# A change to a kernel

A Trainium2 kernel in Tile for eight cores. Each change is traced through the code before it is run; then its result is given, and at the end why.

## The inputs

From the reference program:

~~~python
kernel_name = 'mk_seq_postln_d1_jaxref_r8_83b021'
~~~

The reference program's inputs, by name, type and shape, before any split over the cores:

~~~text
L0_attn_embeddings: bfloat16 [8, 512, 128]
L0_attn_W_Q: bfloat16 [128, 128]
L0_attn_W_K: bfloat16 [128, 128]
L0_attn_W_V: bfloat16 [128, 128]
L0_ffn_gate_w: bfloat16 [128, 8]
L0_ffn_gate_b: bfloat16 [8]
L0_ffn_w1: bfloat16 [8, 128, 512]
L0_ffn_b1: bfloat16 [8, 512]
L0_ffn_w2: bfloat16 [8, 512, 128]
L0_ffn_b2: bfloat16 [8, 128]
L0_ffn_ln_g: bfloat16 [128]
L0_ffn_ln_b: bfloat16 [128]
~~~

## The kernel

This version passes the check below.

~~~python
import concourse.bass as bass
import concourse.tile as tile
from concourse import mybir
from concourse.libnrt import (
    PhysicalAddress,
    get_dma_mask_from_physical,
    logical_to_physical_core_id,
)
F32 = mybir.dt.float32
BF16 = mybir.dt.bfloat16
ALU = mybir.AluOpType
ACT = mybir.ActivationFunctionType
AX = mybir.AxisListType
ET = mybir.EngineType
NEG = -1.0e30
EPS = 1e-5
TEMP = 0.9
def input_shard_spec():
    return {"L0_attn_embeddings": (("core_a", "core_b", "hbm"), None, None)}
def _bcast(ap, parts):
    a = ap.unsqueeze(0)
    return a.broadcast_to([parts, *a.shape[1:]])
def kernel(tc, ins, outs):
    nc = tc.nc
    V, S, T, G = nc.vector, nc.scalar, nc.tensor, nc.gpsimd
    emb = ins["L0_attn_embeddings"]
    out = outs[0]
    scale = 1.0 / float(128.0) ** 0.5
    with (
        tc.sbuf_pool(name="const", bufs=1) as cp,
        tc.sbuf_pool(name="work", bufs=4) as wk,
        tc.sbuf_pool(name="hid", bufs=3) as hp,
        tc.psum_pool(name="ps", bufs=1) as ps,
    ):
        def big():
            return ps.tile([128, 2, 512], F32, name="big", bufs=2)
        def bank():
            return ps.tile([128, 512], F32, name="bank", bufs=4)
        def bankh():
            return ps.tile([128, 1024], BF16, name="bank", bufs=4)
        x_sb = cp.tile([128, 4, 128], BF16, name="x_sb")
        nc.sync.dma_start(out=x_sb[:], in_=emb[0].rearrange("(c p) d -> p c d", p=128))
        wq = cp.tile([128, 128], BF16, name="wq")
        wk_ = cp.tile([128, 128], BF16, name="wk")
        wva = cp.tile([128, 144], BF16, name="wva")
        gw = cp.tile([128, 8], BF16, name="gw")
        gb = cp.tile([1, 8], BF16, name="gb")
        nc.scalar.dma_start(out=wq[:], in_=ins["L0_attn_W_Q"][:, :])
        nc.scalar.dma_start(out=wk_[:], in_=ins["L0_attn_W_K"][:, :])
        nc.sync.dma_start(out=wva[:, 0:128], in_=ins["L0_attn_W_V"][:, :])
        nc.sync.dma_start(out=gw[:], in_=ins["L0_ffn_gate_w"][:, :])
        ident = cp.tile([128, 128], BF16, name="ident")
        V.memset(ident[:], 0.0)
        G.affine_select(out=ident[:], in_=ident[:], compare_op=ALU.not_equal, fill=1.0,
                        base=0, pattern=[[-1, 128]], channel_multiplier=1)
        maskq = cp.tile([128, 128], BF16, name="maskq")
        V.memset(maskq[:], 0.0)
        G.affine_select(out=maskq[:], in_=maskq[:], compare_op=ALU.is_ge, fill=NEG,
                        base=0, pattern=[[-1, 128]], channel_multiplier=1)
        maskk = cp.tile([128, 128], BF16, name="maskk")
        V.memset(maskk[:], 0.0)
        G.affine_select(out=maskk[:], in_=maskk[:], compare_op=ALU.is_ge, fill=NEG,
                        base=0, pattern=[[1, 128]], channel_multiplier=-1)
        negones = cp.tile([128, 128], BF16, name="negones")
        V.memset(negones[:], -1.0)
        ones = cp.tile([128, 128], BF16, name="ones")
        V.memset(ones[:], 1.0)
        mhalf = cp.tile([128, 1], F32, name="mhalf")
        V.memset(mhalf[:], -0.5)
        va = cp.tile([128, 4, 137], BF16, name="va")
        V.memset(va[:, :, 136:137], 1.0)
        x1t = cp.tile([128, 4, 128], BF16, name="x1t")
        V.memset(x1t[:, :, 0:1], 1.0)
        a0 = cp.tile([128, 128], BF16, name="a0")
        sel = cp.tile([8, 8, 128], BF16, name="sel")
        V.memset(sel[:], 0.0)
        G.tensor_copy(a0[:], ident[:])
        G.tensor_scalar(a0[0:1, :], ident[0:1, :], -1.0, None, ALU.add)
        G.tensor_copy(sel[:, :, 0], ident[0:8, 0:8])
        tieb = cp.tile([128, 8], F32, name="tieb")
        for e in range(8):
            G.memset(tieb[:, e:e + 1], -1e-6 * e)
        gath = [cp.tile([128, 7, 128], BF16, name=f"gath{c}") for c in range(4)]
        groups = [list(range(8))]
        with tc.collective(replica_groups=groups, shared_outs=[g[:] for g in gath], sems=4) as cc:
            recv = cc.sems
            b1 = cp.tile([8, 512], BF16, name="b1")
            w1 = cp.tile([128, 8, 512], BF16, name="w1")
            w1p = cp.tile([128, 8, 512], BF16, name="w1p")
            w2 = cp.tile([128, 8, 4, 128], BF16, name="w2")
            b2 = cp.tile([8, 128], BF16, name="b2")
            lng = cp.tile([128, 128], BF16, name="lng")
            lnb = cp.tile([128, 128], BF16, name="lnb")
            w1d = ins["L0_ffn_w1"]
            w2d = ins["L0_ffn_w2"]
            nc.scalar.dma_start(out=gb[:], in_=ins["L0_ffn_gate_b"][:].unsqueeze(0))
            nc.scalar.dma_start(out=b1[:], in_=ins["L0_ffn_b1"][:, :])
            for h in range(4):
                es = slice(2 * h, 2 * h + 2)
                nc.sync.dma_start(out=w1[:, es], in_=w1d[es].rearrange("e d f -> d e f"))
                nc.sync.dma_start(out=w2[:, es], in_=w2d[es].rearrange("e (p q) d -> p e q d", q=4))
            G.dma_start(out=b2[:], in_=ins["L0_ffn_b2"][:, :])
            G.dma_start(out=lnb[:], in_=_bcast(ins["L0_ffn_ln_b"][:], 128))
            G.dma_start(out=lng[:], in_=_bcast(ins["L0_ffn_ln_g"][:], 128))
            xt_ps = bankh()
            for c in range(4):
                T.transpose(xt_ps[:, c * 128:(c + 1) * 128], x_sb[:, c, :], ident[:])
            xt = cp.tile([128, 512], BF16, name="xt")
            V.tensor_copy(xt[:, 0:256], xt_ps[:, 0:256])
            S.copy(xt[:, 256:512], xt_ps[:, 256:512])
            q_ps = bank()
            k_ps = bank()
            T.matmul(q_ps[:], wq[:], xt[:])
            T.matmul(k_ps[:], wk_[:], xt[:])
            qt = cp.tile([128, 512], BF16, name="qt")
            kt = cp.tile([128, 512], BF16, name="kt")
            S.copy(qt[:], q_ps[:])
            V.tensor_copy(kt[:], k_ps[:])
            wvt_ps = bankh()
            T.transpose(wvt_ps[:, 0:128], wva[:, 0:128], ident[:])
            wvt = cp.tile([128, 128], BF16, name="wvt")
            S.copy(wvt[:], wvt_ps[:, 0:128])
            sm_ps = bank()
            T.matmul(sm_ps[:, 0:8], wvt[:], gw[:])
            T.matmul(sm_ps[:, 8:16], ones[:], gw[:])
            T.matmul(sm_ps[:, 16:24], ones[0:1, :], gb[:])
            S.copy(wva[:, 128:136], sm_ps[:, 0:8])
            S.copy(wva[:, 136:144], gw[:])
            csgb = cp.tile([128, 16], F32, name="csgb")
            S.copy(csgb[:, 0:8], sm_ps[:, 8:16])
            V.tensor_tensor(csgb[:, 8:16], sm_ps[:, 16:24], tieb[:], ALU.add)
            xe = cp.tile([128, 4, 136], F32, name="xe")
            G.tensor_copy(xe[:, :, 0:128], x_sb[:])
            for a in range(2):
                v_ps = bank()
                for b in range(2):
                    c = 2 * a + b
                    T.matmul(v_ps[:, b * 144:b * 144 + 144], xt[:, c * 128:(c + 1) * 128], wva[:])
                v3 = v_ps[:, 0:288].rearrange("p (b n) -> p b n", b=2)
                S.copy(va[:, 2 * a:2 * a + 2, 0:136], v3[:, :, 0:136])
                V.tensor_copy(xe[:, 2 * a:2 * a + 2, 128:136], v3[:, :, 136:144])
            y = cp.tile([128, 4, 136], F32, name="y")
            mv = cp.tile([128, 4, 2], F32, name="mv")
            rstd = cp.tile([128, 4], F32, name="rstd")
            x1T = cp.tile([128, 4, 128], BF16, name="x1T")
            logit = cp.tile([128, 4, 8], F32, name="logit")
            m8 = cp.tile([128, 4, 8], F32, name="m8")
            p = cp.tile([128, 4, 8], F32, name="p")
            acc = cp.tile([128, 4, 128], F32, name="acc")
            xb = cp.tile([128, 4, 128], F32, name="xb")
            pts = []
            for i in range(4):
                n = (i + 1) * 128
                qi = qt[:, i * 128:(i + 1) * 128]
                s_ps = big()
                T.matmul(s_ps[:, 0, 0:n], qi, kt[:, 0:n], start=True, stop=False)
                T.matmul(s_ps[:, 0, n - 128:n], ident[:], maskq[:], start=False, stop=True)
                m = wk.tile([128, 1], F32, name="m")
                V.reduce_max(m[:], s_ps[:, 0, 0:n], axis=AX.X)
                dg = wk.tile([128, 128], BF16, name="dg")
                V.tensor_scalar(dg[:], ident[:], m[:], None, ALU.mult)
                st = s_ps[:, 1, 0:n]
                for j in range(i + 1):
                    T.matmul(st[:, j * 128:(j + 1) * 128], kt[:, j * 128:(j + 1) * 128], qi, start=True, stop=False)
                    if j == i:
                        T.matmul(st[:, j * 128:(j + 1) * 128], ident[:], maskk[:], start=False, stop=False)
                    T.matmul(st[:, j * 128:(j + 1) * 128], negones[:], dg[:], start=False, stop=True)
                pt = wk.tile([128, 512], BF16, name="pt")
                S.activation(pt[:, 0:n], st, ACT.Exp, scale=scale)
                pts.append(pt)
            def attend(i):
                pt = pts[i]
                o_ps = bank()
                for j in range(i + 1):
                    T.matmul(o_ps[:, 0:137], pt[:, j * 128:(j + 1) * 128], va[:, j, :],
                             start=(j == 0), stop=(j == i))
                r = wk.tile([128, 1], F32, name="r")
                V.reciprocal(r[:], o_ps[:, 136:137])
                V.scalar_tensor_tensor(y[:, i, :], o_ps[:, 0:136], r[:], xe[:, i, :], ALU.mult, ALU.add)
                bs = wk.tile([128, 6], F32, name="bs")
                V.bn_stats(bs[:], y[:, i, 0:128])
                V.bn_aggr(mv[:, i, :], bs[:])
                ve = wk.tile([128, 1], F32, name="ve")
                V.tensor_scalar(ve[:], mv[:, i, 1:2], EPS, None, ALU.add)
                G.tensor_tensor(rstd[:, i:i + 1], ve[:], mhalf[:], ALU.pow)
                V.tensor_scalar(x1t[:, i, 1:128], y[:, i, 1:128], mv[:, i, 0:1], rstd[:, i:i + 1],
                                ALU.subtract, ALU.mult)
                tp = bankh()
                T.transpose(tp[:, 0:128], x1t[:, i, :], ident[:])
                S.copy(x1T[:, i, :], tp[:, 0:128])
            def gate(i):
                t0 = wk.tile([128, 8], F32, name="t0")
                V.scalar_tensor_tensor(t0[:], csgb[:, 0:8], mv[:, i, 0:1], y[:, i, 128:136], ALU.mult, ALU.subtract,
                                       reverse1=True)
                V.scalar_tensor_tensor(logit[:, i, :], t0[:], rstd[:, i:i + 1], csgb[:, 8:16], ALU.mult, ALU.add)
                V.max(m8[:, i, :], logit[:, i, :])
                nb = wk.tile([128, 1], F32, name="nb")
                V.tensor_scalar(nb[:], m8[:, i, 0:1], m8[:, i, 1:2], -0.5 / TEMP, ALU.add, ALU.mult)
                th = wk.tile([128, 8], F32, name="th")
                S.activation(th[:], logit[:, i, :], ACT.Tanh, bias=nb[:], scale=1.0 / TEMP)
                G.tensor_scalar(th[:], th[:], 0.5, 0.5, ALU.mult, ALU.add)
                V.scalar_tensor_tensor(p[:, i, :], logit[:, i, :], m8[:, i, 1:2], th[:], ALU.is_ge, ALU.mult)
                pb = wk.tile([128, 8], BF16, name="pb")
                G.tensor_copy(pb[:], p[:, i, :])
                tp = bankh()
                T.transpose(tp[0:8, 0:128], pb[:], ident[:])
                pT = wk.tile([8, 128], BF16, name="pT")
                S.copy(pT[:], tp[0:8, 0:128])
                bp = bank()
                T.matmul(bp[:, 0:128], pT[:], b2[:])
                S.copy(acc[:, i, :], bp[:, 0:128])
                G.tensor_scalar(xb[:, i, :], y[:, i, 0:128], mv[:, i, 0:1], rstd[:, i:i + 1], ALU.subtract, ALU.mult)
                G.tensor_tensor(xb[:, i, :], xb[:, i, :], lnb[:], ALU.add)
            def prep(e):
                wp = bank()
                T.matmul(wp[:], a0[:], w1[:, e, :], start=True, stop=False)
                T.matmul(wp[:], sel[:, e, :], b1[:], start=False, stop=True)
                S.copy(w1p[:, e, :], wp[:])
            w1q = w1p[:].rearrange("d e (p q) -> d e q p", q=4)
            def ffn(i):
                for a in range(4):
                    h_ps = big()
                    for b in range(2):
                        for f in range(4):
                            T.matmul(h_ps[:, b, f * 128:(f + 1) * 128], w1q[:, 2 * a + b, f, :], x1T[:, i, :])
                    h = hp.tile([128, 2, 512], BF16, name="h")
                    S.activation(h[:], h_ps[:], ACT.Gelu)
                    y_ps = bank()
                    for b in range(2):
                        e = 2 * a + b
                        for f in range(4):
                            T.matmul(y_ps[:, b * 128:(b + 1) * 128], h[:, b, f * 128:(f + 1) * 128], w2[:, e, f, :],
                                     start=(f == 0), stop=(f == 3))
                    for b in range(2):
                        e = 2 * a + b
                        V.scalar_tensor_tensor(acc[:, i, :], y_ps[:, b * 128:(b + 1) * 128], p[:, i, e:e + 1],
                                               acc[:, i, :], ALU.mult, ALU.add)
            def stats(src):
                bs = wk.tile([128, 6], F32, name="bs")
                V.bn_stats(bs[:], src)
                mv2 = wk.tile([128, 2], F32, name="mv2")
                V.bn_aggr(mv2[:], bs[:])
                ve = wk.tile([128, 1], F32, name="ve")
                V.tensor_scalar(ve[:], mv2[:, 1:2], EPS, None, ALU.add)
                rs2 = wk.tile([128, 1], F32, name="rs2")
                G.tensor_tensor(rs2[:], ve[:], mhalf[:], ALU.pow)
                return mv2, rs2
            def finish(i):
                t = wk.tile([128, 128], F32, name="t")
                mv2, rs2 = stats(acc[:, i, :])
                V.scalar_tensor_tensor(t[:], acc[:, i, :], mv2[:, 0:1], lng[:], ALU.subtract, ALU.mult)
                V.scalar_tensor_tensor(t[:], t[:], rs2[:], xb[:, i, :], ALU.mult, ALU.add)
                mv3, rs3 = stats(t[:])
                res = wk.tile([128, 128], BF16, name="res")
                V.tensor_scalar(res[:], t[:], mv3[:, 0:1], rs3[:], ALU.subtract, ALU.mult)
                ts = slice(i * 128, (i + 1) * 128)
                for arm in tc.SwitchCoreId([ET.Pool, ET.SP], n=256):
                    rank = arm.logical % 8
                    base = arm.logical - rank
                    if rank:
                        dst = logical_to_physical_core_id(base, arm.node_id_4)
                        pa = PhysicalAddress.from_phys(dst, node_id=arm.node_id_4)
                        cc.remote_dma(
                            gath[i][:, rank - 1], res[:], remote_sem=recv[i], pid=pa.pnc, routing_id=pa.rid,
                            dma_engine_mask=get_dma_mask_from_physical(arm.pa.phys, dst),
                        )
                    else:
                        cc.wait_entry_barrier(synchronizes=[gath[i][:]])
                        nc.sync.dma_start(out=out[0, ts], in_=res[:])
                        inc = sum(
                            get_dma_mask_from_physical(
                                logical_to_physical_core_id(base + k, arm.node_id_4), arm.pa.phys
                            ).bit_count()
                            for k in range(1, 8)
                        )
                        cc.wait_inc(recv[i], inc, acquire=[gath[i][:]])
                        nc.sync.dma_start(out=out[1:8, ts].rearrange("r p d -> p r d"), in_=gath[i][:])
            attend(0)
            gate(0)
            for e in range(4):
                prep(e)
            attend(1)
            for e in range(4, 8):
                prep(e)
            attend(2)
            attend(3)
            ffn(0)
            for i in range(1, 4):
                gate(i)
                finish(i - 1)
                ffn(i)
            finish(3)
~~~

## The check

Each version is built for the chip and then run in the instruction-level simulator with its race detector on. The run must end, and the outputs must be finite and agree with the reference within bounds. A version can fail by a data race, a semaphore race, a deadlock, NaN or inf, wrong values, a read of memory that it has not written, or a refusal by the build. The simulator fills memory that was never written with NaN and refuses most reads of bytes that still belong to an earlier tile. Tile gives a tile its slot at its first write; tiles of one tag take their slots in the order in which the code first writes them, while other ready work may be reordered; a deadlock over slots is found when the kernel is built.

## Change 1, to the kernel above

~~~diff
--- before.py
+++ after.py
@@ -32,12 +32,14 @@
         tc.sbuf_pool(name="hid", bufs=3) as hp,
         tc.psum_pool(name="ps", bufs=1) as ps,
     ):
-        def big():
-            return ps.tile([128, 2, 512], F32, name="big", bufs=2)
-        def bank():
-            return ps.tile([128, 512], F32, name="bank", bufs=4)
-        def bankh():
-            return ps.tile([128, 1024], BF16, name="bank", bufs=4)
+        def hbank():
+            return ps.tile([128, 512], F32, name="hb", bufs=4)
+        def ybank():
+            return ps.tile([128, 512], F32, name="yb", bufs=2)
+        def mbank():
+            return ps.tile([128, 512], F32, name="mb", bufs=2)
+        def mbankh():
+            return ps.tile([128, 1024], BF16, name="mb", bufs=2)
         x_sb = cp.tile([128, 4, 128], BF16, name="x_sb")
         nc.sync.dma_start(out=x_sb[:], in_=emb[0].rearrange("(c p) d -> p c d", p=128))
         wq = cp.tile([128, 128], BF16, name="wq")
@@ -45,14 +47,37 @@
         wva = cp.tile([128, 144], BF16, name="wva")
         gw = cp.tile([128, 8], BF16, name="gw")
         gb = cp.tile([1, 8], BF16, name="gb")
-        nc.scalar.dma_start(out=wq[:], in_=ins["L0_attn_W_Q"][:, :])
-        nc.scalar.dma_start(out=wk_[:], in_=ins["L0_attn_W_K"][:, :])
+        b1 = cp.tile([8, 512], BF16, name="b1")
+        w1 = cp.tile([128, 8, 512], BF16, name="w1")
+        w2 = cp.tile([128, 8, 4, 128], BF16, name="w2")
+        b2 = cp.tile([16, 2, 128], BF16, name="b2")
+        lng = cp.tile([128, 128], BF16, name="lng")
+        lnb = cp.tile([128, 128], BF16, name="lnb")
+        w1d = ins["L0_ffn_w1"]
+        w2d = ins["L0_ffn_w2"]
+        nc.sync.dma_start(out=wq[:], in_=ins["L0_attn_W_Q"][:, :])
+        nc.sync.dma_start(out=wk_[:], in_=ins["L0_attn_W_K"][:, :])
         nc.sync.dma_start(out=wva[:, 0:128], in_=ins["L0_attn_W_V"][:, :])
         nc.sync.dma_start(out=gw[:], in_=ins["L0_ffn_gate_w"][:, :])
+        nc.sync.dma_start(out=gb[:], in_=ins["L0_ffn_gate_b"][:].unsqueeze(0))
+        nc.sync.dma_start(out=b1[:], in_=ins["L0_ffn_b1"][:, :])
+        for h in range(4):
+            es = slice(2 * h, 2 * h + 2)
+            nc.sync.dma_start(out=w1[:, es], in_=w1d[es].rearrange("e d f -> d e f"))
+            nc.sync.dma_start(out=w2[:, es], in_=w2d[es].rearrange("e (p q) d -> p e q d", q=4))
+        negones = cp.tile([128, 128], BF16, name="negones")
+        V.memset(negones[:], -1.0)
+        dummy = cp.tile([128, 1], F32, name="dummy")
+        V.memset(dummy[:], 0.0)
+        S.activation(dummy[:], dummy[:], ACT.Exp)
         ident = cp.tile([128, 128], BF16, name="ident")
         V.memset(ident[:], 0.0)
         G.affine_select(out=ident[:], in_=ident[:], compare_op=ALU.not_equal, fill=1.0,
                         base=0, pattern=[[-1, 128]], channel_multiplier=1)
+        wide = negones[:].unsqueeze(1).broadcast_to([128, 4, 128])
+        for k in range(5):
+            warm = hbank()
+            T.matmul(warm[:].rearrange("p (a b) -> p a b", a=4), negones[:], wide)
         maskq = cp.tile([128, 128], BF16, name="maskq")
         V.memset(maskq[:], 0.0)
         G.affine_select(out=maskq[:], in_=maskq[:], compare_op=ALU.is_ge, fill=NEG,
@@ -61,189 +86,184 @@
         V.memset(maskk[:], 0.0)
         G.affine_select(out=maskk[:], in_=maskk[:], compare_op=ALU.is_ge, fill=NEG,
                         base=0, pattern=[[1, 128]], channel_multiplier=-1)
-        negones = cp.tile([128, 128], BF16, name="negones")
-        V.memset(negones[:], -1.0)
         ones = cp.tile([128, 128], BF16, name="ones")
         V.memset(ones[:], 1.0)
         mhalf = cp.tile([128, 1], F32, name="mhalf")
         V.memset(mhalf[:], -0.5)
         va = cp.tile([128, 4, 137], BF16, name="va")
         V.memset(va[:, :, 136:137], 1.0)
-        x1t = cp.tile([128, 4, 128], BF16, name="x1t")
-        V.memset(x1t[:, :, 0:1], 1.0)
-        a0 = cp.tile([128, 128], BF16, name="a0")
-        sel = cp.tile([8, 8, 128], BF16, name="sel")
-        V.memset(sel[:], 0.0)
-        G.tensor_copy(a0[:], ident[:])
-        G.tensor_scalar(a0[0:1, :], ident[0:1, :], -1.0, None, ALU.add)
-        G.tensor_copy(sel[:, :, 0], ident[0:8, 0:8])
         tieb = cp.tile([128, 8], F32, name="tieb")
         for e in range(8):
-            G.memset(tieb[:, e:e + 1], -1e-6 * e)
+            V.memset(tieb[:, e:e + 1], -1e-6 * e)
+        V.memset(b2[:], 0.0)
         gath = [cp.tile([128, 7, 128], BF16, name=f"gath{c}") for c in range(4)]
         groups = [list(range(8))]
         with tc.collective(replica_groups=groups, shared_outs=[g[:] for g in gath], sems=4) as cc:
             recv = cc.sems
-            b1 = cp.tile([8, 512], BF16, name="b1")
-            w1 = cp.tile([128, 8, 512], BF16, name="w1")
-            w1p = cp.tile([128, 8, 512], BF16, name="w1p")
-            w2 = cp.tile([128, 8, 4, 128], BF16, name="w2")
-            b2 = cp.tile([8, 128], BF16, name="b2")
-            lng = cp.tile([128, 128], BF16, name="lng")
-            lnb = cp.tile([128, 128], BF16, name="lnb")
-            w1d = ins["L0_ffn_w1"]
-            w2d = ins["L0_ffn_w2"]
-            nc.scalar.dma_start(out=gb[:], in_=ins["L0_ffn_gate_b"][:].unsqueeze(0))
-            nc.scalar.dma_start(out=b1[:], in_=ins["L0_ffn_b1"][:, :])
-            for h in range(4):
-                es = slice(2 * h, 2 * h + 2)
-                nc.sync.dma_start(out=w1[:, es], in_=w1d[es].rearrange("e d f -> d e f"))
-                nc.sync.dma_start(out=w2[:, es], in_=w2d[es].rearrange("e (p q) d -> p e q d", q=4))
-            G.dma_start(out=b2[:], in_=ins["L0_ffn_b2"][:, :])
-            G.dma_start(out=lnb[:], in_=_bcast(ins["L0_ffn_ln_b"][:], 128))
-            G.dma_start(out=lng[:], in_=_bcast(ins["L0_ffn_ln_g"][:], 128))
-            xt_ps = bankh()
+            xt_ps = mbankh()
             for c in range(4):
                 T.transpose(xt_ps[:, c * 128:(c + 1) * 128], x_sb[:, c, :], ident[:])
             xt = cp.tile([128, 512], BF16, name="xt")
             V.tensor_copy(xt[:, 0:256], xt_ps[:, 0:256])
             S.copy(xt[:, 256:512], xt_ps[:, 256:512])
-            q_ps = bank()
-            k_ps = bank()
+            q_ps = hbank()
+            k_ps = hbank()
             T.matmul(q_ps[:], wq[:], xt[:])
             T.matmul(k_ps[:], wk_[:], xt[:])
             qt = cp.tile([128, 512], BF16, name="qt")
             kt = cp.tile([128, 512], BF16, name="kt")
             S.copy(qt[:], q_ps[:])
-            V.tensor_copy(kt[:], k_ps[:])
-            wvt_ps = bankh()
+            V.tensor_copy(kt[:, 0:256], k_ps[:, 0:256])
+            S.copy(kt[:, 256:512], k_ps[:, 256:512])
+            xe = cp.tile([128, 4, 136], F32, name="xe")
+            sps = {}
+            pts = []
+            ms = []
+            def scores(i):
+                n = (i + 1) * 128
+                qi = qt[:, i * 128:(i + 1) * 128]
+                s_ps = ybank()
+                T.matmul(s_ps[:, 0:n], qi, kt[:, 0:n], start=True, stop=False)
+                T.matmul(s_ps[:, n - 128:n], ident[:], maskq[:], start=False, stop=True)
+                m = wk.tile([128, 1], F32, name="m")
+                V.reduce_max(m[:], s_ps[:, 0:n], axis=AX.X)
+                ms.append(m)
+            def probs(i):
+                n = (i + 1) * 128
+                qi = qt[:, i * 128:(i + 1) * 128]
+                dg = wk.tile([128, 128], BF16, name="dg")
+                S.activation(dg[:], ident[:], ACT.Copy, scale=ms[i][:])
+                st = hbank()
+                for j in range(i + 1):
+                    sj = st[:, j * 128:(j + 1) * 128]
+                    T.matmul(sj, kt[:, j * 128:(j + 1) * 128], qi, start=True, stop=False)
+                    if j == i:
+                        T.matmul(sj, ident[:], maskk[:], start=False, stop=False)
+                    T.matmul(sj, negones[:], dg[:], start=False, stop=True)
+                pt = wk.tile([128, 512], BF16, name="pt")
+                S.activation(pt[:, 0:n], st[:, 0:n], ACT.Exp, scale=scale)
+                pts.append(pt)
+            scores(0)
+            scores(1)
+            probs(0)
+            wvt_ps = mbankh()
             T.transpose(wvt_ps[:, 0:128], wva[:, 0:128], ident[:])
             wvt = cp.tile([128, 128], BF16, name="wvt")
             S.copy(wvt[:], wvt_ps[:, 0:128])
-            sm_ps = bank()
+            sm_ps = mbank()
             T.matmul(sm_ps[:, 0:8], wvt[:], gw[:])
             T.matmul(sm_ps[:, 8:16], ones[:], gw[:])
             T.matmul(sm_ps[:, 16:24], ones[0:1, :], gb[:])
             S.copy(wva[:, 128:136], sm_ps[:, 0:8])
-            S.copy(wva[:, 136:144], gw[:])
+            G.tensor_copy(wva[:, 136:144], gw[:])
             csgb = cp.tile([128, 16], F32, name="csgb")
             S.copy(csgb[:, 0:8], sm_ps[:, 8:16])
             V.tensor_tensor(csgb[:, 8:16], sm_ps[:, 16:24], tieb[:], ALU.add)
-            xe = cp.tile([128, 4, 136], F32, name="xe")
             G.tensor_copy(xe[:, :, 0:128], x_sb[:])
             for a in range(2):
-                v_ps = bank()
+                v_ps = hbank()
                 for b in range(2):
                     c = 2 * a + b
                     T.matmul(v_ps[:, b * 144:b * 144 + 144], xt[:, c * 128:(c + 1) * 128], wva[:])
                 v3 = v_ps[:, 0:288].rearrange("p (b n) -> p b n", b=2)
                 S.copy(va[:, 2 * a:2 * a + 2, 0:136], v3[:, :, 0:136])
                 V.tensor_copy(xe[:, 2 * a:2 * a + 2, 128:136], v3[:, :, 136:144])
+            b1_ps = mbankh()
+            b1v = b1[:].rearrange("e (p q) -> e q p", q=4)
+            for q in range(4):
+                T.transpose(b1_ps[:, q * 8:(q + 1) * 8], b1v[:, q, :], ident[0:8, 0:8])
+            b1t = cp.tile([128, 32], F32, name="b1t")
+            V.tensor_copy(b1t[:], b1_ps[:, 0:32])
             y = cp.tile([128, 4, 136], F32, name="y")
             mv = cp.tile([128, 4, 2], F32, name="mv")
             rstd = cp.tile([128, 4], F32, name="rstd")
-            x1T = cp.tile([128, 4, 128], BF16, name="x1T")
+            x1T = cp.tile([128, 512], BF16, name="x1T")
             logit = cp.tile([128, 4, 8], F32, name="logit")
             m8 = cp.tile([128, 4, 8], F32, name="m8")
             p = cp.tile([128, 4, 8], F32, name="p")
             acc = cp.tile([128, 4, 128], F32, name="acc")
             xb = cp.tile([128, 4, 128], F32, name="xb")
-            pts = []
-            for i in range(4):
-                n = (i + 1) * 128
-                qi = qt[:, i * 128:(i + 1) * 128]
-                s_ps = big()
-                T.matmul(s_ps[:, 0, 0:n], qi, kt[:, 0:n], start=True, stop=False)
-                T.matmul(s_ps[:, 0, n - 128:n], ident[:], maskq[:], start=False, stop=True)
-                m = wk.tile([128, 1], F32, name="m")
-                V.reduce_max(m[:], s_ps[:, 0, 0:n], axis=AX.X)
-                dg = wk.tile([128, 128], BF16, name="dg")
-                V.tensor_scalar(dg[:], ident[:], m[:], None, ALU.mult)
-                st = s_ps[:, 1, 0:n]
-                for j in range(i + 1):
-                    T.matmul(st[:, j * 128:(j + 1) * 128], kt[:, j * 128:(j + 1) * 128], qi, start=True, stop=False)
-                    if j == i:
-                        T.matmul(st[:, j * 128:(j + 1) * 128], ident[:], maskk[:], start=False, stop=False)
-                    T.matmul(st[:, j * 128:(j + 1) * 128], negones[:], dg[:], start=False, stop=True)
-                pt = wk.tile([128, 512], BF16, name="pt")
-                S.activation(pt[:, 0:n], st, ACT.Exp, scale=scale)
-                pts.append(pt)
+            def rsqrt(dst, var):
+                G.scalar_tensor_tensor(dst, var, EPS, mhalf[:], ALU.add, ALU.pow)
             def attend(i):
                 pt = pts[i]
-                o_ps = bank()
+                o_ps = mbank()
                 for j in range(i + 1):
                     T.matmul(o_ps[:, 0:137], pt[:, j * 128:(j + 1) * 128], va[:, j, :],
                              start=(j == 0), stop=(j == i))
-                r = wk.tile([128, 1], F32, name="r")
-                V.reciprocal(r[:], o_ps[:, 136:137])
-                V.scalar_tensor_tensor(y[:, i, :], o_ps[:, 0:136], r[:], xe[:, i, :], ALU.mult, ALU.add)
+                V.scalar_tensor_tensor(y[:, i, :], o_ps[:, 0:136], o_ps[:, 136:137], xe[:, i, :],
+                                       ALU.divide, ALU.add)
                 bs = wk.tile([128, 6], F32, name="bs")
                 V.bn_stats(bs[:], y[:, i, 0:128])
                 V.bn_aggr(mv[:, i, :], bs[:])
-                ve = wk.tile([128, 1], F32, name="ve")
-                V.tensor_scalar(ve[:], mv[:, i, 1:2], EPS, None, ALU.add)
-                G.tensor_tensor(rstd[:, i:i + 1], ve[:], mhalf[:], ALU.pow)
-                V.tensor_scalar(x1t[:, i, 1:128], y[:, i, 1:128], mv[:, i, 0:1], rstd[:, i:i + 1],
+                rsqrt(rstd[:, i:i + 1], mv[:, i, 1:2])
+                x1b = wk.tile([128, 128], BF16, name="x1b")
+                V.tensor_scalar(x1b[:], y[:, i, 0:128], mv[:, i, 0:1], rstd[:, i:i + 1],
                                 ALU.subtract, ALU.mult)
-                tp = bankh()
-                T.transpose(tp[:, 0:128], x1t[:, i, :], ident[:])
-                S.copy(x1T[:, i, :], tp[:, 0:128])
-            def gate(i):
-                t0 = wk.tile([128, 8], F32, name="t0")
-                V.scalar_tensor_tensor(t0[:], csgb[:, 0:8], mv[:, i, 0:1], y[:, i, 128:136], ALU.mult, ALU.subtract,
-                                       reverse1=True)
-                V.scalar_tensor_tensor(logit[:, i, :], t0[:], rstd[:, i:i + 1], csgb[:, 8:16], ALU.mult, ALU.add)
-                V.max(m8[:, i, :], logit[:, i, :])
-                nb = wk.tile([128, 1], F32, name="nb")
-                V.tensor_scalar(nb[:], m8[:, i, 0:1], m8[:, i, 1:2], -0.5 / TEMP, ALU.add, ALU.mult)
-                th = wk.tile([128, 8], F32, name="th")
-                S.activation(th[:], logit[:, i, :], ACT.Tanh, bias=nb[:], scale=1.0 / TEMP)
+                tp = mbankh()
+                T.transpose(tp[:, 0:128], x1b[:], ident[:])
+                S.copy(x1T[:, i * 128:(i + 1) * 128], tp[:, 0:128])
+            def gate(a):
+                t2 = slice(2 * a, 2 * a + 2)
+                sh = [128, 2, 8]
+                cs = csgb[:, 0:8].unsqueeze(1).broadcast_to(sh)
+                gbb = csgb[:, 8:16].unsqueeze(1).broadcast_to(sh)
+                lg = logit[:, t2, :]
+                V.tensor_tensor(lg, cs, mv[:, t2, 0:1].broadcast_to(sh), ALU.mult)
+                V.tensor_tensor(lg, y[:, t2, 128:136], lg, ALU.subtract)
+                V.tensor_tensor(lg, lg, rstd[:, t2].unsqueeze(2).broadcast_to(sh), ALU.mult)
+                V.tensor_tensor(lg, lg, gbb, ALU.add)
+                for i in (2 * a, 2 * a + 1):
+                    V.max(m8[:, i, :], logit[:, i, :])
+                nb = wk.tile([128, 2], F32, name="nb")
+                V.tensor_tensor(nb[:], m8[:, t2, 0], m8[:, t2, 1], ALU.add)
+                z = wk.tile(sh, F32, name="z")
+                V.scalar_tensor_tensor(z[:], lg, 2.0, nb[:].unsqueeze(2).broadcast_to(sh), ALU.mult, ALU.subtract)
+                th = wk.tile(sh, F32, name="th")
+                S.activation(th[:], z[:], ACT.Tanh, scale=0.5 / TEMP)
                 G.tensor_scalar(th[:], th[:], 0.5, 0.5, ALU.mult, ALU.add)
-                V.scalar_tensor_tensor(p[:, i, :], logit[:, i, :], m8[:, i, 1:2], th[:], ALU.is_ge, ALU.mult)
-                pb = wk.tile([128, 8], BF16, name="pb")
-                G.tensor_copy(pb[:], p[:, i, :])
-                tp = bankh()
-                T.transpose(tp[0:8, 0:128], pb[:], ident[:])
-                pT = wk.tile([8, 128], BF16, name="pT")
-                S.copy(pT[:], tp[0:8, 0:128])
-                bp = bank()
-                T.matmul(bp[:, 0:128], pT[:], b2[:])
-                S.copy(acc[:, i, :], bp[:, 0:128])
+                kp = wk.tile(sh, F32, name="kp")
+                V.tensor_tensor(kp[:], lg, m8[:, t2, 1:2].broadcast_to(sh), ALU.is_ge)
+                V.tensor_tensor(p[:, t2, :], kp[:], th[:], ALU.mult)
+                pb = wk.tile([128, 16], BF16, name="pb")
+                G.tensor_copy(pb[:].rearrange("p (a e) -> p a e", a=2), p[:, t2, :])
+                tp = mbankh()
+                T.transpose(tp[0:16, 0:128], pb[:], ident[:])
+                pT = wk.tile([16, 128], BF16, name="pT")
+                S.copy(pT[:], tp[0:16, 0:128])
+                bp = mbank()
+                T.matmul(bp[:, 0:256], pT[:], b2[:].rearrange("k a d -> k (a d)"))
+                S.copy(acc[:, t2, :], bp[:, 0:256].rearrange("p (a d) -> p a d", a=2))
+            def resid(i):
                 G.tensor_scalar(xb[:, i, :], y[:, i, 0:128], mv[:, i, 0:1], rstd[:, i:i + 1], ALU.subtract, ALU.mult)
                 G.tensor_tensor(xb[:, i, :], xb[:, i, :], lnb[:], ALU.add)
-            def prep(e):
-                wp = bank()
-                T.matmul(wp[:], a0[:], w1[:, e, :], start=True, stop=False)
-                T.matmul(wp[:], sel[:, e, :], b1[:], start=False, stop=True)
-                S.copy(w1p[:, e, :], wp[:])
-            w1q = w1p[:].rearrange("d e (p q) -> d e q p", q=4)
-            def ffn(i):
-                for a in range(4):
-                    h_ps = big()
-                    for b in range(2):
-                        for f in range(4):
-                            T.matmul(h_ps[:, b, f * 128:(f + 1) * 128], w1q[:, 2 * a + b, f, :], x1T[:, i, :])
-                    h = hp.tile([128, 2, 512], BF16, name="h")
-                    S.activation(h[:], h_ps[:], ACT.Gelu)
-                    y_ps = bank()
-                    for b in range(2):
-                        e = 2 * a + b
-                        for f in range(4):
-                            T.matmul(y_ps[:, b * 128:(b + 1) * 128], h[:, b, f * 128:(f + 1) * 128], w2[:, e, f, :],
-                                     start=(f == 0), stop=(f == 3))
-                    for b in range(2):
-                        e = 2 * a + b
-                        V.scalar_tensor_tensor(acc[:, i, :], y_ps[:, b * 128:(b + 1) * 128], p[:, i, e:e + 1],
-                                               acc[:, i, :], ALU.mult, ALU.add)
+            w1q = w1[:].rearrange("d e (p q) -> d e q p", q=4)
+            def ffn1(e, t0, nt, hs):
+                n = nt * 128
+                per = 512 // n
+                for k in range(4 // per):
+                    h_ps = hbank()
+                    for j in range(per):
+                        q = k * per + j
+                        T.matmul(h_ps[:, j * n:(j + 1) * n], w1q[:, e, q, :], x1T[:, t0 * 128:t0 * 128 + n])
+                        S.activation(hs[:, q, 0:n], h_ps[:, j * n:(j + 1) * n], ACT.Gelu,
+                                     bias=b1t[:, q * 8 + e:q * 8 + e + 1])
+            def ffn2(e, t0, nt, hs):
+                y_ps = ybank()
+                for t in range(nt):
+                    yt = y_ps[:, t * 128:(t + 1) * 128]
+                    for q in range(4):
+                        T.matmul(yt, hs[:, q, t * 128:(t + 1) * 128], w2[:, e, q, :],
+                                 start=(q == 0), stop=(q == 3))
+                    i = t0 + t
+                    V.scalar_tensor_tensor(acc[:, i, :], yt, p[:, i, e:e + 1], acc[:, i, :], ALU.mult, ALU.add)
             def stats(src):
                 bs = wk.tile([128, 6], F32, name="bs")
                 V.bn_stats(bs[:], src)
                 mv2 = wk.tile([128, 2], F32, name="mv2")
                 V.bn_aggr(mv2[:], bs[:])
-                ve = wk.tile([128, 1], F32, name="ve")
-                V.tensor_scalar(ve[:], mv2[:, 1:2], EPS, None, ALU.add)
                 rs2 = wk.tile([128, 1], F32, name="rs2")
-                G.tensor_tensor(rs2[:], ve[:], mhalf[:], ALU.pow)
+                rsqrt(rs2[:], mv2[:, 1:2])
                 return mv2, rs2
             def finish(i):
                 t = wk.tile([128, 128], F32, name="t")
@@ -275,18 +295,35 @@
                         )
                         cc.wait_inc(recv[i], inc, acquire=[gath[i][:]])
                         nc.sync.dma_start(out=out[1:8, ts].rearrange("r p d -> p r d"), in_=gath[i][:])
+            scores(2)
+            probs(1)
             attend(0)
+            scores(3)
+            probs(2)
+            attend(1)
+            probs(3)
             gate(0)
-            for e in range(4):
-                prep(e)
-            attend(1)
-            for e in range(4, 8):
-                prep(e)
+            for k in range(2):
+                G.dma_start(out=b2[8 * k:8 * k + 8, k], in_=ins["L0_ffn_b2"][:, :])
+            G.dma_start(out=lnb[:], in_=_bcast(ins["L0_ffn_ln_b"][:], 128))
+            G.dma_start(out=lng[:], in_=_bcast(ins["L0_ffn_ln_g"][:], 128))
             attend(2)
             attend(3)
-            ffn(0)
-            for i in range(1, 4):
-                gate(i)
-                finish(i - 1)
-                ffn(i)
+            gate(1)
+            for i in range(4):
+                resid(i)
+            steps = [(e, 0, 2) for e in range(4)] + [(e, 0, 4) for e in range(4, 8)] + [(e, 2, 2) for e in range(4)]
+            prev = None
+            for n, (e, t0, nt) in enumerate(steps):
+                hs = hp.tile([128, 4, 512], BF16, name="hs")
+                ffn1(e, t0, nt, hs)
+                if prev is not None:
+                    ffn2(*prev)
+                prev = (e, t0, nt, hs)
+                if n == 9:
+                    finish(0)
+                if n == 10:
+                    finish(1)
+            ffn2(*prev)
+            finish(2)
             finish(3)
~~~

### Trace

1. The hunks in order.
 - Pools: `big` (2 slots of two banks) and `bank` (4 banks) become `hb` (4), `yb` (2) and `mb` (2).
 - Loads: weight DMAs move to the top, all on `nc.sync`. `b2` becomes [16, 2, 128], and `w1p` is gone.
 - Constants: `negones` moves up, a dummy Exp and five `warm` matmuls are added, `x1t`, `a0` and `sel` go, `tieb` goes to V, and `V.memset(b2[:], 0.0)` appears.
 - Attention: the loop splits into `scores` and `probs`; `dg` moves to S.
 - `b1` is transposed to `b1t`. `attend` divides by a PSUM scalar, and `rsqrt` is one G instruction.
 - `gate` handles two tiles and one 256-column `b2` matmul. `resid` is split off, and `ffn1`/`ffn2` replace `ffn`.
 - Tail: a new schedule; the Pool DMAs of `b2`, `lnb`, `lng` move below `gate(0)`.

2. PSUM space. `hb` 4 + `yb` 2 + `mb` 2 = 8 banks, and each tile is 2 KiB per partition: [128, 512] F32 or [128, 1024] BF16. The PSUM page gives 8 banks. It fits exactly.
 In SBUF, `w1p` (8 KiB) leaves, while `hs` costs 3 × 4 KiB against 3 × 2 KiB for `h`. Growth is not a concern.

3. Slots and deadlock.
 - Five `warm` tiles have one write each and no reader, so the fifth waits only for the first matmul.
 - `q_ps` and `k_ps` are drained by copies. The four `s_ps` tiles share two `yb` slots, each freed by its `reduce_max`, which needs nothing later.
 - The `pt` tag has four tiles on `wk` bufs=4, each live until its own `attend`: enough. `m` also has four.
 - Every `mb` tile is copied out by S or V or read by the division before a later allocation depends on it.
 - `ffn1` with nt=4 takes four `hb` slots, each released by a Gelu that waits only on its matmul and an `hs` slot. `hs` has at most two tiles live at once in code order, against three slots. No cycle is found.

4. `warm` reads `negones` only, memset before it, through a step-0 moving pattern of 4 × 128 = 512 columns. The output is one bank. The dummy Exp reads a memset tile. Both close.

5. Scores and probabilities. For i=0, n=128; for i=3, n=512, one full bank. In `probs` each 128-column group finishes before the next group's `start=True`. Clearing the bank's bits therefore hurts no open group.
 `S.activation(dg[:], ident[:], ACT.Copy, scale=ms[i][:])` uses a [128,1] scale operand; the ScalarE page allows a per-partition pointer scale. The product is the old `dg`.

6. Does `b1t` match the hidden ordering? `b1v` takes element 4p+q of each expert's row; `w1q[:, e, q, :]` takes column 4p+q. The transpose for q lands in columns q*8 to q*8+7, and the Gelu bias reads `q * 8 + e`. For e=7, q=3 that is column 31 of 32. Each transpose writes eight adjacent 2-byte elements from an even offset, so the pairwise write described for transposes is whole words.
 With the bias added here, the `a0`/`sel`/ones-column trick is no longer needed: `x1b` is the full normalized row. This closes.

7. `attend` feeds `o_ps[:, 0:136]` and pointer scalar `o_ps[:, 136:137]`. The PSUM page forbids two PSUM tensor inputs on VectorE, but pointer scalars do not count. `xe` is in SBUF. Legal.
 `rsqrt` on G has only SBUF operands: (var + EPS) ** -0.5. Whether Pool takes this form with `pow` the Trainium skill does not say; the arithmetic is right.

8. `gate(a)` by hand: lg = cs·mean, then y − lg, times rstd, plus gbb, the same as the old `reverse1` chain. z = 2·lg − (m0+m1), and Tanh with scale 0.5/TEMP gives lg/TEMP − 0.5(m0+m1)/TEMP, the old argument. `kp` is the `is_ge` against the second maximum.
 The 16 rows of `pT` are 8a+e. They need `b2` block-diagonal: rows 8k to 8k+7 in block k, zero elsewhere. `b2[8 * k:8 * k + 8, k]` with the memset gives that layout once the DMAs have landed.

9. Who writes `b2` before its first read? The writers are `V.memset(b2[:], 0.0)` and the two Pool DMAs. The first reader is inside `gate(0)`: `T.matmul(bp[:, 0:256], pT[:], b2[:].rearrange("k a d -> k (a d)"))`.
 The tail reads `probs(3)`, `gate(0)`, then `for k in range(2): G.dma_start(out=b2[8 * k:8 * k + 8, k], ...)`. The DMA is written after the reader. Tile derives dependencies from traced order, so the matmul depends on the memset, and the DMA becomes a write after a read that waits for that matmul.
 On every schedule `gate(0)` multiplies by zeros. This is ordered, so it is no race, and the bytes were written, so nothing is NaN.

10. Does anything add the bias later? `S.copy(acc[:, t2, :], bp[:, 0:256]...)` sets `acc[:, 0:2]` to 0. After that only `ffn2` adds y·p into it. `resid` adds `lnb` to `xb`, not `b2`. `gate(1)` comes after the DMAs and gets the right term for tiles 2 and 3.
 So rows 0 to 255 lose Σ p·b2 before the normalization in `finish`. The effect vanishes only if `L0_ffn_b2` is zero or too small to matter. The draw is hidden in `setup_float32`; the printed lines do not show its values.

11. Are `lnb` and `lng` caught the same way? `lnb` is first read in `resid`, `lng` in `finish`, both below their DMAs. These close.

12. The FFN schedule has twelve steps: 0–3 are e 0–3 on tiles 0–1; 4–7 are e 4–7 on all four tiles; 8–11 are e 0–3 on tiles 2–3. `ffn2` runs one step behind, so step 7's runs at n=8. `finish(0)` at n=9 and `finish(1)` at n=10 see all eight experts. `finish(2)` and `finish(3)` follow the last `ffn2`.
 At nt=2, n=256, per=2, with two banks; at nt=4, per=1, with four banks. `x1T[:, t0 * 128:t0 * 128 + n]` ends at 512 at most. In `ffn2` a group closes before the next starts in the same bank, and Tile serializes the V read against the next matmul there. It closes.

13. The collective: `finish` is untouched, with indices 0, 1, 2, 3 once each and the same order on all ranks. The receive counts are unchanged.

14. Weighing: the one fault certain on every schedule is the `b2` load placed after `gate(0)`, leaving half the rows with a zero expert output bias. The result stays finite and ordered. The remaining doubts are the hidden bias values, which could make the omission harmless, and the Pool `pow` form. The forecast is wrong values.

Verdict before the run: it gives wrong values (chance of passing: 22 in 100).

### Result

The version was refused by the build.

~~~text
ValueError: I-283: Engine Pool is invalid for TensorScalarPtr instruction. Must be DVE. A scalar_tensor_tensor runs only on the Vector engine (DVE), and the compiler refuses the program. Use nc.vector.scalar_tensor_tensor
~~~

## Trying a fix

The build refuses a `scalar_tensor_tensor` on Pool (TensorScalarPtr must be DVE). The only one on `G` is in `rsqrt`, added by the change; it serves `attend` and `stats`, so one line refuses all twelve uses: four from `attend`, eight from `finish`. Step 7 left that form open. The repair must supply (var + EPS) ** -0.5 by permitted instructions. `G.tensor_scalar` with an add and `G.tensor_tensor` with `pow` both occur in the passing kernel, so `rsqrt` stays on Pool in two instructions; the message's move to V would need an untried `pow` there. No other `G` call has the refused form. The order found in step 9 is mended too: both `b2` loads must precede `gate(0)`, which otherwise multiplies by the memset's zeros.

~~~diff
--- before.py
+++ after.py
@@ -185,5 +185,6 @@
             xb = cp.tile([128, 4, 128], F32, name="xb")
             def rsqrt(dst, var):
-                G.scalar_tensor_tensor(dst, var, EPS, mhalf[:], ALU.add, ALU.pow)
+                G.tensor_scalar(dst, var, EPS, None, ALU.add)
+                G.tensor_tensor(dst, dst, mhalf[:], ALU.pow)
             def attend(i):
                 pt = pts[i]
@@ -303,7 +304,7 @@
             attend(1)
             probs(3)
-            gate(0)
             for k in range(2):
                 G.dma_start(out=b2[8 * k:8 * k + 8, k], in_=ins["L0_ffn_b2"][:, :])
+            gate(0)
             G.dma_start(out=lnb[:], in_=_bcast(ins["L0_ffn_ln_b"][:], 128))
             G.dma_start(out=lng[:], in_=_bcast(ins["L0_ffn_ln_g"][:], 128))
~~~

Both Pool forms occur in the passing kernel, and the second reads the [128, 1] F32 value that the first wrote on the same partitions. No tile or slot is added. The moved loads follow the memset and precede the first reader, so both halves get the bias. What remains is that the refusal hid the later build checks and the run: the `divide` by a PSUM scalar, the broadcast operands of `gate`, and `Copy` with a pointer scale. A pass is likelier than not. Chance of passing: 77 in 100.

The patched version stopped with an error in the simulator.

~~~text
concourse.bass_interp.WorkerFailure: Worker process crashed during simulation: 1 (exit code 1), 2 (exit code 1), 3 (exit code 1), 4 (exit code 1), 5 (exit code 1), 6 (exit code 1), 7 (exit code 1), 8 (exit code 1)
Worker 1 raised NotImplementedError: DVE TensorScalarPtr wait:S[Pool_88]>=5 out=[dt.float32@y_253_set:[[544, 128], [1, 136]]] in=[dt.float32@mb_277_set:[[512, 128], [1, 136]], dt.float32@mb_277_set+136:[[512, 128], [1, 1]], dt.float32@xe_203_set:[[544, 128], [1, 136]]] op0=AluOpType.divide reverse0=False op1=AluOpType.add reverse1=False apply_transpose=False is_tensor_scalar_addr=False is_scalar_tensor_tensor=True is_tensor_tensor_scan=False negate_second_output=False  update:S[DVE_88]++1 layer=timed_kernel: divide has no VectorE implementation on trn2 (neuron-cc rejects it); use GpSimd
(The other workers' errors are in this exception's `raised`, and on stderr.)
~~~

### A second try, on top of the first

The first cause held: the build now accepts `rsqrt`, and a second fault that the refusal hid shows. Worker 1's message names op0 divide, output `y` with 136 columns, and inputs from an `mb` tile, its scalar at offset 136, and `xe`. That is `attend`'s `scalar_tensor_tensor` on `o_ps[:, 0:136]` with `o_ps[:, 136:137]`. The change put `ALU.divide` there in place of `V.reciprocal` and a multiply, and divide has no VectorE implementation on trn2. GpSimd, which the message suggests, cannot read `o_ps`, since it lies in PSUM. The repair can supply the quotient on V: the passing kernel's reciprocal into `r`, then `ALU.mult`. Here the replaced line is the fault itself. No other printed line divides; the Pool instructions use add, mult, subtract and `pow` as before.

~~~diff
--- before.py
+++ after.py
@@ -193,6 +193,7 @@
                     T.matmul(o_ps[:, 0:137], pt[:, j * 128:(j + 1) * 128], va[:, j, :],
                              start=(j == 0), stop=(j == i))
-                V.scalar_tensor_tensor(y[:, i, :], o_ps[:, 0:136], o_ps[:, 136:137], xe[:, i, :],
-                                       ALU.divide, ALU.add)
+                r = wk.tile([128, 1], F32, name="r")
+                V.reciprocal(r[:], o_ps[:, 136:137])
+                V.scalar_tensor_tensor(y[:, i, :], o_ps[:, 0:136], r[:], xe[:, i, :], ALU.mult, ALU.add)
                 bs = wk.tile([128, 6], F32, name="bs")
                 V.bn_stats(bs[:], y[:, i, 0:128])
~~~

The three lines are those of the passing kernel, and `o_ps` still has column 136 from `va`'s ones. The tag `r` adds four small SBUF slots, one for each `attend`, so no slot is reused and PSUM stays at eight banks. The simulator stopped at `attend`, so `gate`'s broadcasts, the split Gelu with its bias and the tail have not been proved by a run. Their shapes and orders close on paper, which favours a pass. Chance of passing: 82 in 100.

The patched version passed the check.

The patched version passes in the simulator; it was not run on a chip. Both refused forms are cured. It gives up the change's single-instruction `rsqrt` and its fused division. The epsilon add could also stand on V, as in the kernel before the change. Moving the `b2` loads adds no wait beyond what their reader needs, but no run tested that hunk alone, so it is not proven that the old order failed the check.

## Why change 1 failed

Two rules decide the case, and both come from the messages. A `scalar_tensor_tensor` runs only on the Vector engine, and `divide` has no VectorE implementation on trn2. The build enforced the first and so hid the second, which the simulator reported once the first was mended.

The kernel before the change kept to both: `V.tensor_scalar` added EPS, Pool did only `G.tensor_tensor(rstd[:, i:i + 1], ve[:], mhalf[:], ALU.pow)`, and `V.reciprocal(r[:], o_ps[:, 136:137])` came before a multiply.

For the division, moving it to Pool directly is closed as well: the Trainium skill's page "PSUM — Partial Sum Buffer" says that GpSimd cannot touch PSUM.

By the code, the `b2` load placed after `gate(0)` is a separate fault. It was mended before any version reached the end of a run, so no run showed it.

On a chip. The build refuses this version, so no program exists and nothing reaches a chip.

The trace in hindsight. Steps 7 and 14 are the false ones. Step 14 named the `b2` load as the one certain fault and forecast wrong values, while the Pool call was certain to be refused before any value was computed. It also left the division out of the remaining doubts.

Step 7 left the first fault open, and its "Legal" for the division is false. It questioned whether Pool takes the form, yet went on after checking memory and arithmetic. It called the division "Legal" from the PSUM operand rules alone, and the second message contradicts that: the operands were allowed, the operation was not.

What went unweighed was a contrast in the printed code. The kernel before the change issued every `scalar_tensor_tensor` on `V`, spent two instructions on the same add and power, and used a reciprocal with a multiply where the change divides. Each fused form was thus a new pairing of engine and instruction or operation, though only the messages prove them illegal.

Steps 9 and 10 hold by the code: before the patch, `gate(0)` reads `b2` while it holds only the memset. The patched version loads it first. The wrong values forecast from the old order were never run.

To carry over. When a change fuses two instructions into one, or moves work to another engine, check that the engine accepts both that instruction and each of its operations, apart from whether the operands and arithmetic are right. A `scalar_tensor_tensor` belongs on the Vector engine only, and on trn2 that engine has no `divide`. After a refusal by the build, look for a second fault that it hid.
